# A change to a kernel

A Trainium2 kernel in raw Bass. Each change is traced through the code before it is run; then its result is given, and at the end why.

## The inputs

From the reference program:

~~~python
kernel_name = 'mk_flamingo_gated_d1_seqx_r4_b667d5'
~~~

The reference program's inputs, by name, type and shape:

~~~text
x: float32 [4, 512, 256]
ctx_1024: float32 [4, 1601, 256]
itok_BxS_0_511: int32 [4, 512]
g_xattn: float32 [1]
g_ffn: float32 [1]
L0_xattn_Wq: float32 [256, 256]
L0_xattn_Wkv: float32 [512, 256]
L0_xattn_Wo: float32 [256, 256]
L0_ffn_gate_w: float32 [8, 256]
L0_ffn_w1: float32 [8, 256, 1024]
L0_ffn_b1: float32 [8, 1024]
L0_ffn_w2: float32 [8, 1024, 256]
L0_ffn_b2: float32 [8, 256]
~~~

## The kernel

This version passes the check below. Parts that the changes do not touch are left out, as marked.

~~~python
from contextlib import ExitStack
import concourse.bass as bass
from concourse import mybir
P = 128
F32 = mybir.dt.float32
F16 = mybir.dt.float16
BF16 = mybir.dt.bfloat16
I32 = mybir.dt.int32
U8 = mybir.dt.uint8
U32 = mybir.dt.uint32
ALU = mybir.AluOpType
ACT = mybir.ActivationFunctionType
AX_X = mybir.AxisListType.X
HEADS, WIN, TOP_K = 16, 4, 2
EPS = 1e-5
MASKED = -3.0e38
X_SCALE, W_SCALE, H_SCALE = 64.0, 64.0, 4.0
def flamingo_layer(nc, x, ctx_in, seg, g_xattn, g_ffn, Wq, Wkv, Wo, gate_w, w1, b1, w2, b2, out):
    B, S, D = x.shape
    CTX = ctx_in.shape[1]
    E, _, F = w1.shape
    T = B * S // P
    TPB = S // P
    HD = D // HEADS
    KC = D // P
    FC = F // P
    NT = T * TOP_K + E - 1
    N_TOK = B * S
    CHUNKS = CTX // P
    UNITS = 4 * E
    UC = KC * F // 2
    assert TPB == 4 and KC == 2 and FC == 8 and T == 16 and UNITS == 2 * T and D == 256
    xd = nc.dram_tensor("tokens_split", (N_TOK + P, 2 * D), F16).ap()
    acc = nc.dram_tensor("rows_sum", (N_TOK + P, D), F32).ap()
    kvd = nc.dram_tensor("keys_values", (B * CTX, 2 * D), F32).ap()
# ... lines 36 to 45 left out
    with ExitStack() as ctx:
        def sb(name, shape, dt):
            return ctx.enter_context(nc.sbuf_tensor(name, shape, dt))
        def sem(name):
            return ctx.enter_context(nc.semaphore(name))
        w_parts = sb("w_parts", [P, UNITS + 2, 2, UC], F16)
        xs = sb("xs", [P, T, D], F32)
        sel = sb("sel", [P, 2, WIN, 2 * D], F32)
        seg16 = sb("seg16", [P, N_TOK], F16)
        onehot = sb("onehot", [P, 2, WIN, P], BF16)
        kv3 = sb("kv3", [P, 3, B, 2 * D], BF16)
        WqT = sb("WqT", [P, KC, D], F32)
        WoT = sb("WoT", [P, KC, D], F32)
# ... lines 59 to 62 left out
        b2_sb = sb("b2_sb", [E, D], F32)
# ... lines 64 to 72 left out
        ident16 = sb("ident16", [P, P], F16)
        before = sb("before", [P, P], F16)
        ones16 = sb("ones16", [P, P], F16)
        zeros = sb("zeros", [P, 2 * D], F16)
        iota_i = x2[:, 0:P].bitcast(I32)
        iota = sb("iota", [P, P], F32)
        part_i = sb("part_i", [P, WIN], I32)
        part = sb("part", [P, WIN], F32)
        tok_i = sb("tok_i", [P, T], I32)
        tok1 = sb("tok1", [P, T], F32)
        half = sb("half", [P, T], F32)
        segr_i = x2[0:T, P:2 * P].bitcast(I32)
        segr = xn[0:T, 0:P]
# ... lines 86 to 97 left out
        var2 = sb("var2", [P, 1], F32)
# ... lines 99 to 105 left out
        sel0 = sel[:, 0, :, :].rearrange("p j c -> p (j c)")
# ... lines 107 to 116 left out
        seg_i = last_places.bitcast(I32)
        kv_rest = [xsplit[:, :, :].rearrange("p a c -> p (a c)").bitcast(F32), sel0[:, 512:1024]]
        ctxT = [x2T, aT, xnT, sel0[:, 0:256].rearrange("p (k c) -> p k c", k=KC)]
        row_hot = sel[:, :, :, :].rearrange("p a j c -> p (a j c)").rearrange("p (n r) -> p n r", r=P)
        kv_words = kv3[:, :, :, :].rearrange("p a b c -> p (a b c)").bitcast(F32)
        col_val = kv_words[:, 0:2 * T * 2 * NT].rearrange("p (n a q) -> p n a q", a=2, q=NT)
        flat_x2T = x2T[:, :, :].rearrange("p k c -> p (k c)")
        flat_aT = aT[:, :, :].rearrange("p k c -> p (k c)")
        spare = seg16[:, :].bitcast(F32)
        def over(i, *dims, spare=spare):
            names = " ".join("abc"[:len(dims)])
            n = 1
            for d in dims:
                n *= d
            return spare[:, i:i + n].rearrange(f"p ({names}) -> p {names}", **dict(zip("abc", dims)))
# ... lines 132 to 154 left out
        r_si = over(32, 2, T, spare=flat_aT).bitcast(I32)
        r_qi = over(64, 2, T, spare=flat_aT).bitcast(I32)
        r_ri = over(96, 2, T, spare=flat_aT).bitcast(I32)
        r_q = over(128, 2, T, spare=flat_aT)
        r_r = over(160, 2, T, spare=flat_aT)
        r_w = sb("r_w", [P, 2, T], F32)
        r_comb = over(128, T, E, spare=xn[:, :])
        r_combT = last_places[0:E, :].bitcast(F32).rearrange("e (t p) -> e t p", p=P)
        pad_row = sb("pad_row", [P, 1], F32)
        l_empty = flat_x2T[:, 0 * NT:1 * NT]
        l_idx = flat_x2T[:, 1 * NT:2 * NT]
        slot_row = sb("slot_row", [P, NT], I32)
        slot_w = sb("slot_w", [P, NT], F32)
# ... lines 168 to 180 left out
        ps = ctx.enter_context(nc.psum_tensor("ps", [P, 8, 512], F32))
        ps_t = ps[:, 0, :]
        ps_q = ps[:, 1, :]
        ps_sel = ps[:, 2:6, :]
        ps_a = ps[:, 6, :]
        ps_o = ps[:, 7, :]
        ps_ctxT = [ps_t, ps_q, ps_o, ps_a]
        ps_x16 = ps[:, 0, :].bitcast(F16)
        ps_h = [ps[:, 1:3, :].rearrange("p a c -> p (a c)"), ps[:, 3:5, :].rearrange("p a c -> p (a c)")]
        ps_y = [ps[:, 5, :], ps[:, 6, :]]
        names = """unused x_in0 x_in1 x_in2 x_in3 seg_in wraw_in small_in ctx_in w_in0 w_in1 w_in2 w_in3 consts cast_consts
# ... lines 192 to 195 left out
            kprod scored masked topped shifted exped summed inverted prob_ok v_ok aT_ps aT_ok o_ps
            x1_ok stats2 aggr2 var2_ok rstd2_ok x2_ok x2hi_ok xsplit_ok xd_out0 xd_out1 x2T_ps x2T_ok logit_ps logit_ok
            w_scaled w_hi_ok0 w_hi_ok1 w_lo_ok0 w_lo_ok1 zero_out
            rt rt_exp rt_ps list_ps combT_ps combT_ok b2_ps acc_ok acc_out
            gcol_ok scol_ok gathered0 gathered1 xT_ps xT_ok h_ps silu_ok hhi_ok hlo_ok y_ps y_ok scattered out_done""".split()
        s = {n: sem(n) for n in names}
        block = ctx.enter_context(nc.Block())
        def wait(eng, name, value):
            if not isinstance(value, int) or value > 0:
                eng.wait_ge(s[name], value)
        def wait_apart(eng, name, value):
            wait(eng, name, value)
            if not isinstance(value, int):
                eng.sem_inc(s["unused"], 1)
        def half_count(t, parity):
            return 8 * (t - parity) + 16
        def attention_steps(eng, step, lead, lag):
            def fixed(t):
                step(t, t % 4, lambda d: 0 <= t + d < T)
            for t in range(-lead, 4):
                fixed(t)
            with eng.Fori(1, 3) as b:
                for k in range(4):
                    step(b * 4 + k, k, lambda d: True)
            for t in range(12, T + lag):
                fixed(t)
        def expert_steps(eng, step, lead, lag):
            def fixed(q):
                step(q, q % 2, lambda d: 0 <= q + d < NT)
            for q in range(-lead, 4):
                fixed(q)
            with eng.Fori(2, (NT - 4) // 2) as i:
                for k in range(2):
                    step(i * 2 + k, k, lambda d: True)
            for q in range((NT - 4) // 2 * 2, NT + lag):
                fixed(q)
        def at(v):
            return slice(v, v + 1) if isinstance(v, int) else bass.ds(v, 1)
        def tile_of(ap, v):
            return ap[:, at(v), :].rearrange("p o c -> p (o c)")
        def spread_mid(ap, n):
            return ap.rearrange("p (o c) -> p o c", o=1).to_broadcast([P, n, ap.shape[1]])
        def raw(u):
            return w_parts[:, at(u + 2), :, :].rearrange("p o a c -> p (o a c)").bitcast(F32)
        def part_of(u, a):
            return w_parts[:, at(u), a, :].rearrange("p o c -> p (o c)")
        def flag(eng):
            eng.wait_ge(s["seg_flag"], 1)
            return eng.value_load(general_i[0:1, 0:1], min_val=0, max_val=1)
        @block.sync
        def _(sp):
            sp.dma_start(segr_i[:, :], seg_tiles).then_inc(s["seg_in"], 16)
            sp.dma_start(seg_i, seg_row.to_broadcast([P, N_TOK])).then_inc(s["seg_in"], 16)
            sp.dma_start(wq_raw, Wq.rearrange("(o p) c -> p o c", p=P)).then_inc(s["wraw_in"], 16)
            sp.dma_start(wkv_raw, Wkv.rearrange("(o p) c -> p o c", p=P)).then_inc(s["wraw_in"], 16)
            sp.dma_start(wo_raw, Wo.rearrange("(o p) c -> p o c", p=P)).then_inc(s["wraw_in"], 16)
            sp.dma_start(ctx0, ctx_first).then_inc(s["ctx_in"], 16)
            sp.wait_ge(s["consts"], 6)
            sp.dma_start(xd[N_TOK:N_TOK + P, :], zeros[:, :]).then_inc(s["zero_out"], 16)
            sp.dma_start(acc[N_TOK:N_TOK + P, :], zeros[:, :].bitcast(F32)).then_inc(s["zero_out"], 16)
            def chunk(n, row):
                sp.dma_start(ctx_g, ctx_rows[bass.ds(row, P), :]).then_inc(s["g_ctx"], 16)
                sp.wait_ge(s["g_kv"], n + 1)
                sp.dma_start(kvd[bass.ds(row, P), :], kv_g).then_inc(s["g_stored"], 16)
                wait_apart(sp, "g_stored", n * 16 + 16)
            def weights_in(t, k):
                e = t // 2 if isinstance(t, int) else (t - k) // 2 + k // 2
                if k % 2 == 0:
                    src = w1_v[at(e), :, :, :].rearrange("o p k f -> p (o k) f")
                    shape = dict(k=KC)
                else:
                    src = w2_v[at(e), :, :, :].rearrange("o p c n -> p (o c) n")
                    shape = dict(k=FC)
                places = slice(2 * t + 2, 2 * t + 4) if isinstance(t, int) else bass.ds(t * 2 + 2, 2)
                dst = w_parts[:, places, :, :].rearrange("p u a c -> p (u a c)").bitcast(F32)\
                    .rearrange("p (k n) -> p k n", **shape)
                sp.dma_start(dst, src).then_inc(s[f"w_in{k}"], 16)
# ... lines 273 to 284 left out
            def step(t, k, live):
                if live(4):
                    wait_apart(sp, f"w_in{k}", (t - k) * 4 + 16)
                    weights_in(t + 4, k)
                if live(-2):
                    wait_apart(sp, "xsplit_ok", t - 1)
                    sp.dma_start(xd_v[at(t - 2), :, :].rearrange("o p d -> p (o d)"),
                                 xsplit[:, k % 2, :]).then_inc(s[f"xd_out{k % 2}"], 16)
            attention_steps(sp, step, 0, 2)
            for b in range(B):
                sp.wait_ge(s["acc_ok"], TPB * (b + 1))
                sp.dma_start(acc_v[:, TPB * b:TPB * b + TPB, :],
                             xs[:, TPB * b:TPB * b + TPB, :]).then_inc(s["acc_out"], 16)
            sp.wait_ge(s["scattered"], 16 * NT)
            sp.dma_start(out_rows, acc[0:N_TOK, :]).then_inc(s["out_done"], 16)
            sp.wait_ge(s["out_done"], 16)
            for n in range(2):
                sp.wait_ge(s[f"xd_out{n}"], 16 * T // 2)
            sp.wait_ge(s["zero_out"], 32)
        @block.gpsimd
        def _(pool):
# ... lines 306 to 318 left out
            pool.iota(iota_i[:, :], pattern=[[1, P]], base=0, channel_multiplier=0).then_inc(s["consts"], 1)
            pool.iota(part_i[:, :], pattern=[[1, WIN]], base=0, channel_multiplier=1).then_inc(s["consts"], 1)
            pool.iota(tok_i[:, :], pattern=[[P, T]], base=1, channel_multiplier=1).then_inc(s["consts"], 1)
            for b in range(B):
                pool.dma_start(xs[:, TPB * b:TPB * b + TPB, :], x_v[:, TPB * b:TPB * b + TPB, :])\
                    .then_inc(s[f"x_in{b}"], 16)
            pool.wait_ge(s["aggr1"], T)
            pool.tensor_scalar(rstd1[:, :], mv1[:, :, 1], EPS, None, ALU.add).then_inc(s["var1"], 1)
            pool.wait_ge(s["var1"], 1)
            pool.tensor_tensor(rstd1[:, :], rstd1[:, :], half[:, :], ALU.pow).then_inc(s["rstd1_ok"], 1)
            general = flag(pool)
            def step(t, k, live):
                if live(1):
                    with pool.If(general > 0):
                        pool.wait_ge(s["g_stored"], 16 * B * (CHUNKS + 1))
                        pool.wait_ge(s["setup"], 1)
                        wait(pool, "aT_ps", t)
                        for j in range(WIN):
                            pool.tensor_copy(win_col[:, j, :], win_i[:, at(t + 1), j]).then_inc(s["g_col"], 1)
                        wait_apart(pool, "g_col", t * WIN + 2 * WIN)
                        for j in range(WIN):
                            pool.indirect_dma_start(sel[:, (k + 1) % 2, j, :], None, kvd,
                                                    bass.IndirectOffsetOnAxis(win_col[:, j, :], 0))\
                                .then_inc(s["g_rows"], 16)
                        pool.wait_ge(s["g_rows"], t * 16 * WIN + 32 * WIN)
                        for j in range(WIN):
                            pool.sem_inc(s["sel_ok"], 1)
                if live(-2):
                    pool.wait_ge(s["x2hi_ok"], t - 1)
                    n = k % 2
                    pool.tensor_tensor(xsplit[:, n, D:2 * D], x2[:, :], xsplit[:, n, 0:D], ALU.subtract)\
                        .then_inc(s["xsplit_ok"], 1)
                if live(0):
                    pool.wait_ge(s["prob_ok"], t + 1)
                    v = sel[:, k % 2, :, D:2 * D].rearrange("p j (h d) -> p j h d", d=HD)
                    pr = prob[:, k % 2, :, :].rearrange("p j (h o) -> p j h o", o=1).to_broadcast([P, WIN, HEADS, HD])
                    pool.tensor_tensor(v, v, pr, ALU.mult).then_inc(s["v_ok"], 1)
                if live(-1):
                    n = (k + 1) % 2
                    wait_apart(pool, "aggr2", t)
                    pool.tensor_scalar(var2[:, :], mv2[:, n, 1:2], EPS, X_SCALE ** -2, ALU.add, ALU.mult).then_inc(s["var2_ok"], 1)
                    pool.wait_ge(s["var2_ok"], t)
                    pool.tensor_tensor(rstd2[:, n, :], var2[:, :], half[:, 0:1], ALU.pow)\
                        .then_inc(s["rstd2_ok"], 1)
                if live(0):
                    pool.wait_ge(s["w_scaled"], t + 1)
                    pool.tensor_tensor(part_of(t * 2 + 1, 1), raw(t * 2 + 1), part_of(t * 2 + 1, 0), ALU.subtract)\
                        .then_inc(s["w_lo_ok1"], 1)
            attention_steps(pool, step, 1, 2)
            for n in range(2):
                pool.wait_ge(s[f"xd_out{n}"], 16 * T // 2)
            pool.wait_ge(s["zero_out"], 32)
            pool.wait_ge(s["rt"], RT_LIST)
            def moe(q, k, live):
                if live(3):
                    n = (k + 1) % 2
                    wait(pool, f"gathered{n}", half_count(q + 1, n))
                    pool.tensor_copy(gcol[:, n, :], slot_row[:, at(q + 3)]).then_inc(s["gcol_ok"], 1)
                    wait(pool, "gcol_ok", q + 4)
                    wait_apart(pool, "xT_ps", q + 2)
                    pool.indirect_dma_start(xg[n], None, xd, bass.IndirectOffsetOnAxis(gcol[:, n, :], 0))\
                        .then_inc(s[f"gathered{n}"], 16)
                if live(-1):
                    n = (k + 1) % 2
                    if isinstance(q, int) and q == 1:
                        pool.wait_ge(s["acc_out"], 16 * B)
                    wait(pool, "scattered", q * 16 - 16)
                    pool.tensor_copy(scol[:, n, :], slot_row[:, at(q - 1)]).then_inc(s["scol_ok"], 1)
                    wait(pool, "scol_ok", q)
                    wait_apart(pool, "y_ok", q)
                    pool.indirect_dma_start(acc, bass.IndirectOffsetOnAxis(scol[:, n, :], 0), y_sb[n], None,
                                            compute_op=ALU.add).then_inc(s["scattered"], 16)
            expert_steps(pool, moe, 3, 1)
            pool.wait_ge(s["scattered"], 16 * NT)
        @block.scalar
        def _(act):
# ... lines 395 to 399 left out
            act.dma_start(gate_raw[:, :], gate_w).then_inc(s["small_in"], 16)
            act.dma_start(b2_sb[:, :], b2).then_inc(s["small_in"], 16)
            act.wait_ge(s["small_in"], 80)
            act.activation(tanh_g[:, :], gates[:, :], ACT.Tanh).then_inc(s["gates_t"], 1)
            act.wait_ge(s["ps_wT"], 1)
            act.activation(WqT[:, :, :].rearrange("p k c -> p (k c)"), ps_sel[:, 0, :], ACT.Copy).then_inc(s["wT"], 1)
            act.activation(WkvT[:, 0, :], ps_sel[:, 1, :], ACT.Copy).then_inc(s["wT"], 1)
            act.activation(WkvT[:, 1, :], ps_sel[:, 2, :], ACT.Copy).then_inc(s["wT"], 1)
            act.activation(WoT[:, :, :].rearrange("p k c -> p (k c)"), ps_sel[:, 3, :], ACT.Copy).then_inc(s["wT"], 1)
            act.wait_ge(s["ps_small"], 1)
            act.activation(gateT[:, :, :].rearrange("p k c -> p (k c)"), ps_a[:, 0:KC * E], ACT.Copy)\
                .then_inc(s["small_T"], 1)
            act.activation(b1T[:, :], ps_a[:, 64:64 + E * FC], ACT.Copy).then_inc(s["small_T"], 1)
            for b in range(B):
                act.wait_ge(s["ctxT_ps"], b + 1)
                act.activation(ctxT[b][:, :, :].rearrange("p k c -> p (k c)"), ps_ctxT[b][:, 0:256], ACT.Copy)\
                    .then_inc(s["ctxT_sb"], 1)
            for b in range(B + 1):
                if b < B:
                    act.wait_ge(s["kv_ps"], b + 1)
                    act.activation(kv3[:, 0, b, :], ps_sel[:, b, :], ACT.Copy).then_inc(s["kv_hi"], 1)
                if b > 0:
                    act.wait_ge(s["kv_r"], b)
                    act.activation(kv3[:, 1, b - 1, :], kv_rest[(b - 1) % 2], ACT.Copy).then_inc(s["kv_mid"], 1)
            general = flag(act)
            def chunk(n):
                act.wait_ge(s["g_ctxT_ps"], n + 1)
                act.activation(ctxT_g.rearrange("p k c -> p (k c)"), ps_t[:, 0:256], ACT.Copy).then_inc(s["g_ctxT"], 1)
                act.wait_ge(s["g_kv_ps"], n + 1)
                act.activation(kv_g, ps_sel[:, 0, :], ACT.Copy).then_inc(s["g_kv"], 1)
# ... lines 430 to 432 left out
            def step(t, k, live):
                if live(1):
                    act.wait_ge(s["xnT_ps"], t + 2)
                    wait(act, "q_ps", t + 1)
                    act.activation(xnT[:, :, :].rearrange("p k c -> p (k c)"), ps_t[:, 0:256], ACT.Copy)\
                        .then_inc(s["xnT_ok"], 1)
                if live(-1):
                    act.wait_ge(s["aT_ps"], t)
                    wait(act, "o_ps", t - 1)
                    act.activation(aT[:, :, :].rearrange("p k c -> p (k c)"), ps_a[:, 0:256], ACT.Copy)\
                        .then_inc(s["aT_ok"], 1)
                if live(0):
                    act.wait_ge(s[f"w_in{k}"], (t - k) * 4 + 16)
                    wait_apart(act, "w_lo_ok0", t)
                    act.activation(part_of(t * 2, 0), raw(t * 2), ACT.Copy, scale=W_SCALE).then_inc(s["w_hi_ok0"], 1)
                if live(-2):
                    act.wait_ge(s["x2T_ps"], t - 1)
                    wait(act, "logit_ps", t - 2)
                    act.activation(x2T[:, :, :].rearrange("p k c -> p (k c)"), ps_t[:, 256:512], ACT.Copy)\
                        .then_inc(s["x2T_ok"], 1)
                if live(0):
                    act.wait_ge(s["shifted"], t + 1)
                    act.activation(prob[:, k % 2, :, :].rearrange("p j h -> p (j h)"),
                                   score[:, k % 2, :, :].rearrange("p j h -> p (j h)"), ACT.Exp,
                                   scale=float(HD) ** -0.5).then_inc(s["exped"], 1)
                if live(1):
                    with act.If(general < 1):
                        wait(act, "aT_ps", t)
                        for j in range(WIN):
                            act.wait_ge(s["sel_ps"], t * WIN + (WIN + j + 1))
                            act.activation(sel[:, (k + 1) % 2, j, :], ps_sel[:, j, :], ACT.Copy)\
                                .then_inc(s["sel_ok"], 1)
                if live(-2):
                    act.wait_ge(s["logit_ps"], t - 1)
                    act.activation(tile_of(logit, t - 2), ps_a[:, 256:256 + E], ACT.Copy, scale=1.0 / X_SCALE)\
                        .then_inc(s["logit_ok"], 1)
                if live(0):
                    act.wait_ge(s[f"w_in{k}"], (t - k) * 4 + 16)
                    wait_apart(act, "w_lo_ok1", t)
                    act.activation(part_of(t * 2 + 1, 0), raw(t * 2 + 1), ACT.Copy, scale=W_SCALE)\
                        .then_inc(s["w_hi_ok1"], 1)
                    wait_apart(act, "w_hi_ok1", t + 1)
                    act.activation(raw(t * 2 + 1), raw(t * 2 + 1), ACT.Copy, scale=W_SCALE)\
                        .then_inc(s["w_scaled"], 1)
            attention_steps(act, step, 1, 2)
            act.wait_ge(s["rt"], RT_SHIFT)
            act.activation(r_ex[:, :, :], r_tmp[:, :, :], ACT.Exp).then_inc(s["rt_exp"], 1)
            for g in range(4):
                act.wait_ge(s["combT_ps"], g + 1)
                act.activation(r_combT[:, 4 * g:4 * g + 4, :].rearrange("e t p -> e (t p)"), ps_sel[0:E, g, :],
                               ACT.Copy).then_inc(s["combT_ok"], 1)
            def moe(q, k, live):
                if live(0):
                    e = act.value_load(tile_e[0:1, at(q)], min_val=0, max_val=E - 1)
                    biases = b1T[:, bass.ds(e * FC, FC)]
                    wait(act, "hlo_ok", q * 2 - 2)
                    for c in range(FC):
                        if c % 4 == 0:
                            act.wait_ge(s["h_ps"], q * 2 + (c // 4 + 1))
                        act.activation(h32[k][:, c * P:c * P + P], ps_h[k][:, c * P:c * P + P], ACT.Silu,
                                       bias=biases[:, c:c + 1], scale=1.0 / (X_SCALE * W_SCALE))\
                            .then_inc(s["silu_ok"], 1)
            act.wait_ge(s["rt"], RT_LIST)
            expert_steps(act, moe, 0, 0)
        @block.tensor
        def _(pe):
# ... lines 499 to 509 left out
            for c in range(KC):
                pe.transpose(ps_a[:, c * E:c * E + E], gate_raw[:, c * P:c * P + P], ident[0:E, 0:E])
            pe.transpose(ps_a[:, 64:64 + E * FC], b1_raw[:, :], ident[0:E * FC, 0:E * FC]).then_inc(s["ps_small"], 1)
            pe.wait_ge(s["seg_f"], 1)
            pe.wait_ge(s["wT"], 4)
            pe.transpose(ps_sel[:, 3, 0:T], segr[:, :], ident[0:T, 0:T]).then_inc(s["segt_ps"], 1)
            pe.wait_ge(s["ctx_in"], 16)
            pe.wait_ge(s["small_T"], 2)
# ... lines 518 to 529 left out
            def chunk(n):
                pe.wait_ge(s["g_ctx"], n * 16 + 16)
                for c in range(KC):
                    mm = pe.transpose(ps_t[:, P * c:P * c + P], ctx_g[:, c * P:c * P + P], ident[:, :])
                mm.then_inc(s["g_ctxT_ps"], 1)
                pe.wait_ge(s["g_ctxT"], n + 1)
                for c in range(KC):
                    mm = pe.matmul(ps_sel[:, 0, :], ctxT_g[:, c, :], WkvT[:, c, :], start=(c == 0), stop=(c == KC - 1))
                mm.then_inc(s["g_kv_ps"], 1)
# ... lines 539 to 600 left out
            def attention_pe():
                def fixed(t):
                    step(t, t % 4, lambda d: 0 <= t + d < T)
                for t in range(-1, 4):
                    fixed(t)
                with pe.Fori(1, 3) as b:
                    pe_batch[0] = b
                    for k in range(4):
                        step(b * 4 + k, k, lambda d: True)
                for t in range(12, T + 2):
                    fixed(t)
            attention_pe()
            pe.wait_ge(s["rt"], RT_PAIRS)
            m16 = r_m16[:, :, :].rearrange("p t e -> p (t e)")
            pe.matmul(ps_q[:, 0:P], before[:, :], m16, start=True, stop=True)
            pe.matmul(ps_q[:, P:2 * P], ones16[:, :], m16, start=True, stop=True).then_inc(s["rt_ps"], 1)
            pe.wait_ge(s["rt"], RT_COMB)
            for t in range(T):
                mm = pe.transpose(ps_sel[0:E, t // 4, (t % 4) * P:(t % 4) * P + P], r_comb[:, t, :], ident[:, :])
                if t % 4 == 3:
                    mm.then_inc(s["combT_ps"], 1)
            pe.wait_ge(s["rt"], RT_HOT)
            for n in range(2 * T):
                mm = pe.matmul(ps_o[:, 0:2 * NT], row_hot[:, n, :],
                               col_val[:, n, :, :].rearrange("p a q -> p (a q)"),
                               start=(n == 0), stop=(n == 2 * T - 1))
            mm.then_inc(s["list_ps"], 1)
            pe.wait_ge(s["combT_ok"], 4)
            for t in range(T):
                bank = ps_a if t % 2 == 0 else ps_t
                wait(pe, "acc_ok", t - 1)
                pe.matmul(bank[:, 0:D], r_combT[:, t, :], b2_sb[:, :], start=True, stop=True).then_inc(s["b2_ps"], 1)
            pe.wait_ge(s["w_lo_ok0"], T)
            pe.wait_ge(s["w_lo_ok1"], T)
            pe.wait_ge(s["acc_ok"], T)
            expert_of = [pe.alloc_register(f"expert_{n}") for n in range(2)]
            expert_before = [pe.alloc_register(f"expert_before_{n}") for n in range(2)]
            w_bytes = w_parts[:, :, :, :].rearrange("p u a c -> p (u a c)").bitcast(U8)
            def expert_byte(register):
                return pe.snap(pe.snap(register, min_val=0, max_val=E - 1) * (4 * 2 * UC * 2))
            def weights_at(first, unit, part, column, n):
                return w_bytes[:, bass.ds(first + (((unit * 2 + part) * UC + column) * 2), n * 2)].bitcast(F16)
            def moe(q, k, live):
                n = (k + 1) % 2
                if live(1):
                    if isinstance(q, int) and q == -1:
                        pe.reg_load(expert_of[n], tile_e[0:1, q + 1:q + 2])
                    up_first = expert_byte(expert_of[n])
                    pe.wait_ge(s["xT_ok"], q + 2)
                    wait(pe, "silu_ok", q * FC)
                if live(-1):
                    down_first = expert_byte(expert_before[n])
                    wait(pe, "y_ok", q - 2)
                for c in range(FC):
                    if live(1):
                        products = []
                        for kc in range(KC):
                            hi = weights_at(up_first, kc, 0, c * P, P)
                            lo = weights_at(up_first, kc, 1, c * P, P)
                            products += [(hi, xT[n][:, kc, :]), (hi, xT[n][:, KC + kc, :]), (lo, xT[n][:, kc, :])]
                        for i, (w, xx) in enumerate(products):
                            mm = pe.matmul(ps_h[n][:, c * P:c * P + P], w, xx, start=(i == 0),
                                           stop=(i == len(products) - 1))
                        if c % 4 == 3:
                            mm.then_inc(s["h_ps"], 1)
                    if live(-1):
                        if c % 4 == 0:
                            pe.wait_ge(s["hlo_ok"], q * 2 + (c // 4 - 1))
                        rhi = weights_at(down_first, KC + c // 4, 0, c % 4 * D, D)
                        rlo = weights_at(down_first, KC + c // 4, 1, c % 4 * D, D)
                        hi, lo = h_hi[n][:, c * P:c * P + P], h_lo[n][:, c * P:c * P + P]
                        pe.matmul(ps_y[n][:, 0:D], hi, rhi, start=(c == 0), stop=False)
                        pe.matmul(ps_y[n][:, 0:D], hi, rlo, start=False, stop=False)
                        mm = pe.matmul(ps_y[n][:, 0:D], lo, rhi, start=False, stop=(c == FC - 1))
                        if c == FC - 1:
                            mm.then_inc(s["y_ps"], 1)
                    if live(2) and c == FC // 2:
                        wait(pe, f"gathered{k}", half_count(q + 2, k))
                        wait(pe, "xT_ok", q + 2)
                        for h in range(4):
                            mm = pe.transpose(ps_x16[:, h * P:h * P + P], xg[k][:, h * P:h * P + P], ident16[:, :])
                        mm.then_inc(s["xT_ps"], 1)
                if k == 1:
                    for m in range(2):
                        if live(m):
                            pe.reg_mov(expert_before[(k + m) % 2], expert_of[(k + m) % 2])
                    if live(3):
                        both = slice(q + 2, q + 4) if isinstance(q, int) else bass.ds(q + 2, 2)
                        pe.reg_load([expert_of[1], expert_of[0]], tile_e[0:1, both])
            expert_steps(pe, moe, 2, 1)
        @block.vector
        def _(dve):
            v = nc.vector
            dve.wait_ge(s["consts"], 13)
            v.tensor_copy(ident16[:, :], ident[:, :]).then_inc(s["cast_consts"], 1)
            v.tensor_copy(iota[:, :], iota_i[:, :]).then_inc(s["cast_consts"], 1)
            v.tensor_copy(part[:, :], part_i[:, :]).then_inc(s["cast_consts"], 1)
            v.tensor_copy(tok1[:, :], tok_i[:, :]).then_inc(s["cast_consts"], 1)
            dve.wait_ge(s["cast_consts"], 4)
            v.tensor_scalar(pad_row[:, :], part[:, 0:1], float(N_TOK + 1), None, ALU.add).then_inc(s["cast_consts"], 1)
            dve.wait_ge(s["seg_in"], 32)
            v.tensor_copy(segr[:, :], segr_i[:, :]).then_inc(s["seg_f"], 1)
# ... lines 703 to 705 left out
            dve.wait_ge(s["seg_cast"], 2)
            v.tensor_scalar(general_i[:, :], seg_max[:, :], float(P), None, ALU.is_ge).then_inc(s["seg_flag"], 1)
            for b in range(B):
                dve.wait_ge(s[f"x_in{b}"], 16)
                for t in range(TPB * b, TPB * b + TPB):
                    v.bn_stats(st1[:, t, :], xs[:, t, :]).then_inc(s["stats1"], 1)
            for t in range(T):
                dve.wait_ge(s["stats1"], t + 1)
                v.bn_aggr(mv1[:, t, :], st1[:, t, :]).then_inc(s["aggr1"], 1)
            dve.wait_ge(s["segt_ps"], 1)
            v.tensor_copy(segt[:, :], ps_sel[:, 3, 0:T]).then_inc(s["seg_cast"], 1)
            dve.wait_ge(s["seg_cast"], 3)
            for j in range(WIN):
                v.tensor_scalar(mask[:, :, j], segt[:, :], float(j), MASKED, ALU.is_lt, ALU.mult)
                v.tensor_scalar(win_f[:, :, j], segt[:, :], float(-j), 0.0, ALU.add, ALU.max).then_inc(s["seg_cast"], 1)
            dve.wait_ge(s["seg_cast"], 3 + WIN)
            for b in range(B):
# ... lines 723 to 734 left out
                        .then_inc(s["kv_done"], 1)
            dve.wait_ge(s["rstd1_ok"], 1)
            dve.wait_ge(s["gates_t"], 1)
            general = flag(dve)
            def step(t, k, live):
                c, n = k % 2, (k + 1) % 2
                if live(-2):
# ... lines 742 to 747 left out
                if live(0):
                    keys = sel[:, c, :, 0:D]
                    dve.wait_ge(s["q_ps"], t + 1)
                    dve.wait_ge(s["sel_ok"], t * WIN + WIN)
                    v.tensor_tensor(keys, keys, spread_mid(ps_q[:, 0:D], WIN), ALU.mult).then_inc(s["kprod"], 1)
                if live(-2):
                    dve.wait_ge(s["x2_ok"], t - 1)
# ... lines 755 to 760 left out
                if live(0):
                    dve.wait_ge(s["scored"], t + 1)
                    m = tile_of(mask, t).rearrange("p (j o) -> p j o", o=1).to_broadcast([P, WIN, HEADS])
                    v.tensor_tensor(score[:, c, :, :], score[:, c, :, :], m, ALU.add).then_inc(s["masked"], 1)
                if live(0):
                    dve.wait_ge(s["masked"], t + 1)
# ... lines 767 to 811 left out
            done = [0]
            def link(ins):
                done[0] += 1
                ins.then_inc(s["rt"], 1)
                dve.wait_ge(s["rt"], done[0])
            def by_expert(ap):
                return ap.rearrange("p (t o) -> p t o", o=1).to_broadcast([P, T, E])
# ... lines 819 to 822 left out
            assert done[0] == RT_SHIFT
            dve.wait_ge(s["rt_exp"], 1)
            link(v.tensor_reduce(r_sum[:, :], r_ex[:, :, :], AX_X, ALU.add))
            link(v.reciprocal(r_rs[:, :], r_sum[:, :]))
# ... lines 827 to 846 left out
            link(ins)
            link(v.tensor_tensor(r_comb[:, :, :], r_ex[:, :, :], r_tmp[:, :, :], ALU.add))
            assert done[0] == RT_COMB
            dve.wait_ge(s["rt_ps"], 1)
            totals = ps_q[:, P:2 * P].rearrange("p (t e) -> p e t", e=E)
            link(v.tensor_copy(r_tot[:, :, :], totals))
            link(v.tensor_tensor_scan(r_inc[:, :, :].rearrange("p e t -> p (e t)"),
# ... lines 854 to 868 left out
            link(v.tensor_copy(r_si[:, :, :], r_slot[:, :, :]))
            v.tensor_scalar(r_qi[:, :, :], r_si[:, :, :], 7, None, ALU.logical_shift_right)
            link(v.tensor_scalar(r_ri[:, :, :], r_si[:, :, :], P - 1, None, ALU.bitwise_and))
            v.tensor_copy(r_q[:, :, :], r_qi[:, :, :])
            link(v.tensor_copy(r_r[:, :, :], r_ri[:, :, :]))
            link(v.tensor_scalar(r_w[:, :, :], r_w[:, :, :], 1.0 / (H_SCALE * W_SCALE), None, ALU.mult))
            dve.wait_ge(s["aT_ps"], T)
            r_all = r_r[:, :, :].rearrange("p a t -> p (a t)").rearrange("p (n o) -> p n o", o=1)
            q_all = r_q[:, :, :].rearrange("p a t -> p (a t)").rearrange("p (n o) -> p n o", o=1)
            w_all = r_w[:, :, :].rearrange("p a t -> p (a t)").rearrange("p (n o) -> p n o", o=1)
            v.tensor_tensor(row_hot, spread_mid(iota[:, :], 2 * T), r_all.to_broadcast([P, 2 * T, P]), ALU.is_equal)
            link(v.tensor_tensor(col_val[:, :, 0, :], spread_mid(iota[:, 0:NT], 2 * T),
                                 q_all.to_broadcast([P, 2 * T, NT]), ALU.is_equal))
            link(v.tensor_tensor(col_val[:, :, 1, :], col_val[:, :, 0, :], w_all.to_broadcast([P, 2 * T, NT]), ALU.mult))
            for a in range(2):
                half_val = col_val[:, T * a:T * a + T, 0, :]
                ins = v.tensor_tensor(half_val, half_val,
                                      tok1[:, :].rearrange("p (t o) -> p t o", o=1).to_broadcast([P, T, NT]), ALU.mult)
            link(ins)
            assert done[0] == RT_HOT
            tiles = iota[:, 0:NT].rearrange("p (q o) -> p q o", o=1).to_broadcast([P, NT, E])
            for n in range(2):
                dve.wait_ge(s[f"xd_out{n}"], 16 * T // 2)
            link(v.tensor_tensor(l_cmp[:, :, :], spread_mid(r_end[:, :], NT), tiles, ALU.is_le))
            link(v.tensor_reduce(l_e[:, :], l_cmp[:, :, :], AX_X, ALU.add))
            link(v.tensor_scalar(tile_e[:, :], l_e[:, :], float(E - 1), None, ALU.min))
            dve.wait_ge(s["list_ps"], 1)
            link(v.tensor_scalar(l_empty[:, :], ps_o[:, 0:NT], 0.5, pad_row[:, 0:1], ALU.is_lt, ALU.mult))
            link(v.tensor_scalar(l_idx[:, :], ps_o[:, 0:NT], -1.0, None, ALU.add))
            v.tensor_copy(slot_w[:, :], ps_o[:, NT:2 * NT])
            link(v.tensor_tensor(slot_row[:, :], l_idx[:, :], l_empty[:, :], ALU.add))
            assert done[0] == RT_LIST
            for t in range(T):
                dve.wait_ge(s["b2_ps"], t + 1)
                bank = ps_a if t % 2 == 0 else ps_t
                v.tensor_tensor(xs[:, t, :], bank[:, 0:D], xs[:, t, :], ALU.add).then_inc(s["acc_ok"], 1)
            def moe(q, k, live):
                if live(0):
                    for h in range(2):
                        cols = slice(512 * h, 512 * h + 512)
                        dve.wait_ge(s["silu_ok"], q * FC + 4 * (h + 1))
                        wait(dve, "y_ps", q - 1)
                        v.tensor_scalar(h_hi[k][:, cols], h32[k][:, cols], H_SCALE, None, ALU.mult)\
                            .then_inc(s["hhi_ok"], 1)
                        dve.wait_ge(s["hhi_ok"], q * 2 + (h + 1))
                        v.scalar_tensor_tensor(out=h_lo[k][:, cols], in0=h32[k][:, cols], scalar=H_SCALE,
                                               in1=h_hi[k][:, cols], op0=ALU.mult, op1=ALU.subtract)\
                            .then_inc(s["hlo_ok"], 1)
                if live(2):
                    dve.wait_ge(s["xT_ps"], q + 3)
                    wait(dve, "h_ps", q * 2 + 2)
                    v.tensor_copy(xT[k].rearrange("p a c -> p (a c)"), ps_x16[:, 0:512]).then_inc(s["xT_ok"], 1)
                if live(-1):
                    n = (k + 1) % 2
                    dve.wait_ge(s["y_ps"], q)
                    wait(dve, "scattered", q * 16 - 32)
                    v.tensor_scalar(y_sb[n], ps_y[n][:, 0:D], slot_w[:, at(q - 1)], None, ALU.mult)\
                        .then_inc(s["y_ok"], 1)
            expert_steps(dve, moe, 2, 1)
RT_SHIFT, RT_PAIRS, RT_COMB, RT_HOT, RT_LIST = 2, 10, 13, 35, 41
_INS = ["x", "ctx_1024", "itok_BxS_0_511", "g_xattn", "g_ffn", "L0_xattn_Wq", "L0_xattn_Wkv", "L0_xattn_Wo",
        "L0_ffn_gate_w", "L0_ffn_w1", "L0_ffn_b1", "L0_ffn_w2", "L0_ffn_b2"]
def kernel(**inputs):
    import numpy as _np
    import concourse.bacc as _bacc
    from concourse import mybir as _mybir
    from concourse.bass_utils import run_bass_kernel_spmd as _run
    nc = _bacc.Bacc("TRN2", target_bir_lowering=False, num_devices=1)
    arrays, args = {}, []
    for name in _INS:
        a = _np.ascontiguousarray(inputs[name])
        arrays[f"in_{name}"] = a
        args.append(nc.dram_tensor(f"in_{name}", a.shape, _mybir.dt.from_np(a.dtype), kind="ExternalInput").ap())
    shape = inputs["x"].shape
    args.append(nc.dram_tensor("out_0", shape, _mybir.dt.float32, kind="ExternalOutput").ap())
    flamingo_layer(nc, *args)
    r = _run(nc, [arrays], core_ids=[0])
    return r.results[0]["out_0"]
~~~

## The check

Each version is built for the chip and then run in the instruction-level simulator with its race detector on. The run must end, and the outputs must be finite and agree with the reference within bounds. A version can fail by a data race, a semaphore race, a deadlock, NaN or inf, wrong values, a read of memory that it has not written, or a refusal by the build. The simulator fills memory that was never written with NaN and refuses most reads of bytes that still belong to an earlier tile.

## Change 1, to the kernel above

~~~diff
--- before.py
+++ after.py
@@ -15,6 +15,7 @@
 EPS = 1e-5
 MASKED = -3.0e38
 X_SCALE, W_SCALE, H_SCALE = 64.0, 64.0, 4.0
+W_UNSCALE = 1.0 / (H_SCALE * W_SCALE) / W_SCALE
 def flamingo_layer(nc, x, ctx_in, seg, g_xattn, g_ffn, Wq, Wkv, Wo, gate_w, w1, b1, w2, b2, out):
     B, S, D = x.shape
     CTX = ctx_in.shape[1]
@@ -73,13 +74,14 @@
         ident16 = sb("ident16", [P, P], F16)
         before = sb("before", [P, P], F16)
         ones16 = sb("ones16", [P, P], F16)
-        zeros = sb("zeros", [P, 2 * D], F16)
+        zeros = onehot[:, 0, :, :].rearrange("p j r -> p (j r)").bitcast(F16)
         iota_i = x2[:, 0:P].bitcast(I32)
         iota = sb("iota", [P, P], F32)
+        iota16 = sb("iota16", [P, P], F16)
+        tok16 = sb("tok16", [P, T], F16)
         part_i = sb("part_i", [P, WIN], I32)
         part = sb("part", [P, WIN], F32)
         tok_i = sb("tok_i", [P, T], I32)
-        tok1 = sb("tok1", [P, T], F32)
         half = sb("half", [P, T], F32)
         segr_i = x2[0:T, P:2 * P].bitcast(I32)
         segr = xn[0:T, 0:P]
@@ -117,9 +119,11 @@
         seg_i = last_places.bitcast(I32)
         kv_rest = [xsplit[:, :, :].rearrange("p a c -> p (a c)").bitcast(F32), sel0[:, 512:1024]]
         ctxT = [x2T, aT, xnT, sel0[:, 0:256].rearrange("p (k c) -> p k c", k=KC)]
-        row_hot = sel[:, :, :, :].rearrange("p a j c -> p (a j c)").rearrange("p (n r) -> p n r", r=P)
+        row_hot = sel0.bitcast(F16).rearrange("p (n r) -> p n r", r=P)
         kv_words = kv3[:, :, :, :].rearrange("p a b c -> p (a b c)").bitcast(F32)
-        col_val = kv_words[:, 0:2 * T * 2 * NT].rearrange("p (n a q) -> p n a q", a=2, q=NT)
+        col_val = kv3[:, :, :, :].rearrange("p a b c -> p (a b c)").bitcast(F16)[:, 0:2 * T * 3 * NT]\
+            .rearrange("p (n i q) -> p n i q", i=3, q=NT)
+        b2_rows = [w[:, i, :] for w in (WqT, WoT) for i in range(2)]
         flat_x2T = x2T[:, :, :].rearrange("p k c -> p (k c)")
         flat_aT = aT[:, :, :].rearrange("p k c -> p (k c)")
         spare = seg16[:, :].bitcast(F32)
@@ -155,12 +159,12 @@
         r_si = over(32, 2, T, spare=flat_aT).bitcast(I32)
         r_qi = over(64, 2, T, spare=flat_aT).bitcast(I32)
         r_ri = over(96, 2, T, spare=flat_aT).bitcast(I32)
-        r_q = over(128, 2, T, spare=flat_aT)
-        r_r = over(160, 2, T, spare=flat_aT)
+        r_pair = flat_aT[:, 128:192].bitcast(F16).rearrange("p (v n) -> p v n", v=4)
         r_w = sb("r_w", [P, 2, T], F32)
         r_comb = over(128, T, E, spare=xn[:, :])
         r_combT = last_places[0:E, :].bitcast(F32).rearrange("e (t p) -> e t p", p=P)
         pad_row = sb("pad_row", [P, 1], F32)
+        l_w = flat_x2T[:, 3 * NT:4 * NT]
         l_empty = flat_x2T[:, 0 * NT:1 * NT]
         l_idx = flat_x2T[:, 1 * NT:2 * NT]
         slot_row = sb("slot_row", [P, NT], I32)
@@ -185,6 +189,7 @@
         ps_a = ps[:, 6, :]
         ps_o = ps[:, 7, :]
         ps_ctxT = [ps_t, ps_q, ps_o, ps_a]
+        b2_bank = [ps_a, ps_t, ps_sel[:, 0, :], ps_sel[:, 1, :]]
         ps_x16 = ps[:, 0, :].bitcast(F16)
         ps_h = [ps[:, 1:3, :].rearrange("p a c -> p (a c)"), ps[:, 3:5, :].rearrange("p a c -> p (a c)")]
         ps_y = [ps[:, 5, :], ps[:, 6, :]]
@@ -196,7 +201,7 @@
             kprod scored masked topped shifted exped summed inverted prob_ok v_ok aT_ps aT_ok o_ps
             x1_ok stats2 aggr2 var2_ok rstd2_ok x2_ok x2hi_ok xsplit_ok xd_out0 xd_out1 x2T_ps x2T_ok logit_ps logit_ok
             w_scaled w_hi_ok0 w_hi_ok1 w_lo_ok0 w_lo_ok1 zero_out
-            rt rt_exp rt_ps list_ps combT_ps combT_ok b2_ps acc_ok acc_out
+            rt rt_exp rt_ps list_ps combT_ps combT_ok b2_ps b2_rows_ok acc_ok acc_out
             gcol_ok scol_ok gathered0 gathered1 xT_ps xT_ok h_ps silu_ok hhi_ok hlo_ok y_ps y_ok scattered out_done""".split()
         s = {n: sem(n) for n in names}
         block = ctx.enter_context(nc.Block())
@@ -252,7 +257,7 @@
             sp.dma_start(ctx0, ctx_first).then_inc(s["ctx_in"], 16)
             sp.wait_ge(s["consts"], 6)
             sp.dma_start(xd[N_TOK:N_TOK + P, :], zeros[:, :]).then_inc(s["zero_out"], 16)
-            sp.dma_start(acc[N_TOK:N_TOK + P, :], zeros[:, :].bitcast(F32)).then_inc(s["zero_out"], 16)
+            sp.dma_start(acc[N_TOK:N_TOK + P, :], zeros.bitcast(F32)).then_inc(s["zero_out"], 16)
             def chunk(n, row):
                 sp.dma_start(ctx_g, ctx_rows[bass.ds(row, P), :]).then_inc(s["g_ctx"], 16)
                 sp.wait_ge(s["g_kv"], n + 1)
@@ -365,11 +370,19 @@
                     pool.tensor_tensor(part_of(t * 2 + 1, 1), raw(t * 2 + 1), part_of(t * 2 + 1, 0), ALU.subtract)\
                         .then_inc(s["w_lo_ok1"], 1)
             attention_steps(pool, step, 1, 2)
+            def add_b2(t):
+                pool.wait_ge(s["b2_rows_ok"], t + 1)
+                pool.tensor_tensor(xs[:, t, :], b2_rows[t % 4], xs[:, t, :], ALU.add).then_inc(s["acc_ok"], 1)
+            for t in range(T // 2):
+                add_b2(t)
             for n in range(2):
                 pool.wait_ge(s[f"xd_out{n}"], 16 * T // 2)
             pool.wait_ge(s["zero_out"], 32)
             pool.wait_ge(s["rt"], RT_LIST)
             def moe(q, k, live):
+                if isinstance(q, int) and q == 0:
+                    for t in range(T // 2, T):
+                        add_b2(t)
                 if live(3):
                     n = (k + 1) % 2
                     wait(pool, f"gathered{n}", half_count(q + 1, n))
@@ -477,10 +490,15 @@
             attention_steps(act, step, 1, 2)
             act.wait_ge(s["rt"], RT_SHIFT)
             act.activation(r_ex[:, :, :], r_tmp[:, :, :], ACT.Exp).then_inc(s["rt_exp"], 1)
+            act.activation(var2[:, :], half[:, 0:1], ACT.Silu).then_inc(s["unused"], 1)
             for g in range(4):
                 act.wait_ge(s["combT_ps"], g + 1)
                 act.activation(r_combT[:, 4 * g:4 * g + 4, :].rearrange("e t p -> e (t p)"), ps_sel[0:E, g, :],
                                ACT.Copy).then_inc(s["combT_ok"], 1)
+            for t in range(T):
+                act.wait_ge(s["b2_ps"], t + 1)
+                wait(act, "acc_ok", t - 3)
+                act.activation(b2_rows[t % 4], b2_bank[t % 4][:, 0:D], ACT.Copy).then_inc(s["b2_rows_ok"], 1)
             def moe(q, k, live):
                 if live(0):
                     e = act.value_load(tile_e[0:1, at(q)], min_val=0, max_val=E - 1)
@@ -619,20 +637,26 @@
                 mm = pe.transpose(ps_sel[0:E, t // 4, (t % 4) * P:(t % 4) * P + P], r_comb[:, t, :], ident[:, :])
                 if t % 4 == 3:
                     mm.then_inc(s["combT_ps"], 1)
-            pe.wait_ge(s["rt"], RT_HOT)
+            def b2_part(t):
+                if t < 4:
+                    pe.wait_ge(s["combT_ok"], 4)
+                wait(pe, "b2_rows_ok", t - 3)
+                pe.matmul(b2_bank[t % 4][:, 0:D], r_combT[:, t, :], b2_sb[:, :], start=True, stop=True)\
+                    .then_inc(s["b2_ps"], 1)
+            for t in range(T // 2):
+                b2_part(t)
             for n in range(2 * T):
-                mm = pe.matmul(ps_o[:, 0:2 * NT], row_hot[:, n, :],
-                               col_val[:, n, :, :].rearrange("p a q -> p (a q)"),
+                if n % T == 0:
+                    pe.wait_ge(s["rt"], RT_HOT + n // T)
+                mm = pe.matmul(ps_o[:, 0:3 * NT], row_hot[:, n, :],
+                               col_val[:, n, :, :].rearrange("p i q -> p (i q)"),
                                start=(n == 0), stop=(n == 2 * T - 1))
             mm.then_inc(s["list_ps"], 1)
-            pe.wait_ge(s["combT_ok"], 4)
-            for t in range(T):
-                bank = ps_a if t % 2 == 0 else ps_t
-                wait(pe, "acc_ok", t - 1)
-                pe.matmul(bank[:, 0:D], r_combT[:, t, :], b2_sb[:, :], start=True, stop=True).then_inc(s["b2_ps"], 1)
+            for t in range(T // 2, T):
+                b2_part(t)
             pe.wait_ge(s["w_lo_ok0"], T)
             pe.wait_ge(s["w_lo_ok1"], T)
-            pe.wait_ge(s["acc_ok"], T)
+            pe.wait_ge(s["b2_rows_ok"], T)
             expert_of = [pe.alloc_register(f"expert_{n}") for n in range(2)]
             expert_before = [pe.alloc_register(f"expert_before_{n}") for n in range(2)]
             w_bytes = w_parts[:, :, :, :].rearrange("p u a c -> p (u a c)").bitcast(U8)
@@ -695,8 +719,9 @@
             v.tensor_copy(ident16[:, :], ident[:, :]).then_inc(s["cast_consts"], 1)
             v.tensor_copy(iota[:, :], iota_i[:, :]).then_inc(s["cast_consts"], 1)
             v.tensor_copy(part[:, :], part_i[:, :]).then_inc(s["cast_consts"], 1)
-            v.tensor_copy(tok1[:, :], tok_i[:, :]).then_inc(s["cast_consts"], 1)
-            dve.wait_ge(s["cast_consts"], 4)
+            v.tensor_copy(tok16[:, :], tok_i[:, :]).then_inc(s["cast_consts"], 1)
+            v.tensor_copy(iota16[:, :], iota_i[:, :]).then_inc(s["cast_consts"], 1)
+            dve.wait_ge(s["cast_consts"], 5)
             v.tensor_scalar(pad_row[:, :], part[:, 0:1], float(N_TOK + 1), None, ALU.add).then_inc(s["cast_consts"], 1)
             dve.wait_ge(s["seg_in"], 32)
             v.tensor_copy(segr[:, :], segr_i[:, :]).then_inc(s["seg_f"], 1)
@@ -735,6 +760,7 @@
                         .then_inc(s["kv_done"], 1)
             dve.wait_ge(s["rstd1_ok"], 1)
             dve.wait_ge(s["gates_t"], 1)
+            dve.wait_ge(s["zero_out"], 32)
             general = flag(dve)
             def step(t, k, live):
                 c, n = k % 2, (k + 1) % 2
@@ -847,6 +873,10 @@
             link(ins)
             link(v.tensor_tensor(r_comb[:, :, :], r_ex[:, :, :], r_tmp[:, :, :], ALU.add))
             assert done[0] == RT_COMB
+            w_all = r_w[:, :, :].rearrange("p a t -> p (a t)")
+            link(v.tensor_scalar(w_all, w_all, W_SCALE, None, ALU.mult))
+            link(v.tensor_copy(r_pair[:, 2, :], w_all))
+            link(v.tensor_tensor(r_pair[:, 3, :], w_all, r_pair[:, 2, :], ALU.subtract))
             dve.wait_ge(s["rt_ps"], 1)
             totals = ps_q[:, P:2 * P].rearrange("p (t e) -> p e t", e=E)
             link(v.tensor_copy(r_tot[:, :, :], totals))
@@ -869,23 +899,22 @@
             link(v.tensor_copy(r_si[:, :, :], r_slot[:, :, :]))
             v.tensor_scalar(r_qi[:, :, :], r_si[:, :, :], 7, None, ALU.logical_shift_right)
             link(v.tensor_scalar(r_ri[:, :, :], r_si[:, :, :], P - 1, None, ALU.bitwise_and))
-            v.tensor_copy(r_q[:, :, :], r_qi[:, :, :])
-            link(v.tensor_copy(r_r[:, :, :], r_ri[:, :, :]))
-            link(v.tensor_scalar(r_w[:, :, :], r_w[:, :, :], 1.0 / (H_SCALE * W_SCALE), None, ALU.mult))
+            v.tensor_copy(r_pair[:, 0, :], r_qi[:, :, :].rearrange("p a t -> p (a t)"))
+            link(v.tensor_copy(r_pair[:, 1, :], r_ri[:, :, :].rearrange("p a t -> p (a t)")))
             dve.wait_ge(s["aT_ps"], T)
-            r_all = r_r[:, :, :].rearrange("p a t -> p (a t)").rearrange("p (n o) -> p n o", o=1)
-            q_all = r_q[:, :, :].rearrange("p a t -> p (a t)").rearrange("p (n o) -> p n o", o=1)
-            w_all = r_w[:, :, :].rearrange("p a t -> p (a t)").rearrange("p (n o) -> p n o", o=1)
-            v.tensor_tensor(row_hot, spread_mid(iota[:, :], 2 * T), r_all.to_broadcast([P, 2 * T, P]), ALU.is_equal)
-            link(v.tensor_tensor(col_val[:, :, 0, :], spread_mid(iota[:, 0:NT], 2 * T),
-                                 q_all.to_broadcast([P, 2 * T, NT]), ALU.is_equal))
-            link(v.tensor_tensor(col_val[:, :, 1, :], col_val[:, :, 0, :], w_all.to_broadcast([P, 2 * T, NT]), ALU.mult))
+            def over_tiles(value, n):
+                return value.rearrange("p (n o) -> p n o", o=1).to_broadcast([P, value.shape[1], n])
+            link(v.tensor_tensor(col_val[:, :, 0, :], spread_mid(iota16[:, 0:NT], 2 * T),
+                                 over_tiles(r_pair[:, 0, :], NT), ALU.is_equal))
+            v.tensor_tensor(col_val[:, :, 1, :], col_val[:, :, 0, :], over_tiles(r_pair[:, 2, :], NT), ALU.mult)
+            link(v.tensor_tensor(col_val[:, :, 2, :], col_val[:, :, 0, :], over_tiles(r_pair[:, 3, :], NT), ALU.mult))
             for a in range(2):
                 half_val = col_val[:, T * a:T * a + T, 0, :]
-                ins = v.tensor_tensor(half_val, half_val,
-                                      tok1[:, :].rearrange("p (t o) -> p t o", o=1).to_broadcast([P, T, NT]), ALU.mult)
-            link(ins)
-            assert done[0] == RT_HOT
+                v.tensor_tensor(half_val, half_val, over_tiles(tok16[:, :], NT), ALU.mult)
+            for a in range(2):
+                link(v.tensor_tensor(row_hot[:, T * a:T * a + T, :], spread_mid(iota16[:, :], T),
+                                     over_tiles(r_pair[:, 1, T * a:T * a + T], P), ALU.is_equal))
+                assert done[0] == RT_HOT + a
             tiles = iota[:, 0:NT].rearrange("p (q o) -> p q o", o=1).to_broadcast([P, NT, E])
             for n in range(2):
                 dve.wait_ge(s[f"xd_out{n}"], 16 * T // 2)
@@ -895,13 +924,11 @@
             dve.wait_ge(s["list_ps"], 1)
             link(v.tensor_scalar(l_empty[:, :], ps_o[:, 0:NT], 0.5, pad_row[:, 0:1], ALU.is_lt, ALU.mult))
             link(v.tensor_scalar(l_idx[:, :], ps_o[:, 0:NT], -1.0, None, ALU.add))
-            v.tensor_copy(slot_w[:, :], ps_o[:, NT:2 * NT])
+            v.tensor_scalar(l_w[:, :], ps_o[:, 2 * NT:3 * NT], W_UNSCALE, None, ALU.mult)
             link(v.tensor_tensor(slot_row[:, :], l_idx[:, :], l_empty[:, :], ALU.add))
+            link(v.scalar_tensor_tensor(out=slot_w[:, :], in0=ps_o[:, NT:2 * NT], scalar=W_UNSCALE,
+                                        in1=l_w[:, :], op0=ALU.mult, op1=ALU.add))
             assert done[0] == RT_LIST
-            for t in range(T):
-                dve.wait_ge(s["b2_ps"], t + 1)
-                bank = ps_a if t % 2 == 0 else ps_t
-                v.tensor_tensor(xs[:, t, :], bank[:, 0:D], xs[:, t, :], ALU.add).then_inc(s["acc_ok"], 1)
             def moe(q, k, live):
                 if live(0):
                     for h in range(2):
@@ -925,7 +952,7 @@
                     v.tensor_scalar(y_sb[n], ps_y[n][:, 0:D], slot_w[:, at(q - 1)], None, ALU.mult)\
                         .then_inc(s["y_ok"], 1)
             expert_steps(dve, moe, 2, 1)
-RT_SHIFT, RT_PAIRS, RT_COMB, RT_HOT, RT_LIST = 2, 10, 13, 35, 41
+RT_SHIFT, RT_PAIRS, RT_COMB, RT_HOT, RT_LIST = 2, 10, 13, 37, 45
 _INS = ["x", "ctx_1024", "itok_BxS_0_511", "g_xattn", "g_ffn", "L0_xattn_Wq", "L0_xattn_Wkv", "L0_xattn_Wo",
         "L0_ffn_gate_w", "L0_ffn_w1", "L0_ffn_b1", "L0_ffn_w2", "L0_ffn_b2"]
 def kernel(**inputs):
~~~

### Trace

1. The diff in order.
 - Constant `W_UNSCALE`.
 - `zeros` becomes an F16 view of `onehot[:, 0]`. New `iota16` and `tok16`; `tok1` goes.
 - `row_hot` is F16 over `sel0`. `col_val` is F16 over `kv3` with three planes. `b2_rows` are four views of WqT and WoT.
 - `r_pair` replaces `r_q`, `r_r`. `l_w` sits in flat_x2T. `b2_bank` is four PSUM banks (6, 0, 2, 3).
 - New semaphore `b2_rows_ok`.
 - Pool: `add_b2` for tiles 0-7 before the RT_LIST wait, tiles 8-15 at `q == 0` of its `moe`.
 - Scalar: a dummy Silu into `var2`, then a loop copying b2 banks to `b2_rows`.
 - Tensor: `b2_part` 0-7, the list matmuls in two halves, `b2_part` 8-15, then a wait on `b2_rows_ok`.
 - Vector: casts, a `zero_out` wait, split weights, new one-hots, `slot_w` from two planes; the b2 add loop goes.
 - RT_HOT 37, RT_LIST 45.

2. Shapes. UNITS = 4E = 2T = 32, so E = 8; NT = 32 + 7 = 39; N_TOK = 2048 and B = 4. `col_val` needs 32*3*39 = 3744 halves of the 3*4*512 = 6144 in kv3. `row_hot` needs 32*128 = 4096 halves, and sel0 holds 4*512 words = 4096 floats. `r_pair` takes 64 words = 128 halves = 4 by 32. `l_w` ends at 156 of 256. The list output is 117 columns, inside one 2 KiB bank. `zeros` is 4*128 = 512 halves = 2*D. All fit.

3. Can `tok16` hold the token numbers? They run 1 to 2048, and fp16 represents every integer to 2048. Tile indices 0-38 and rows 0-127 are exact too. Each weight is split into a high and a low fp16 half, summed in `slot_w`. The scale is consistent: times 64 before, divided by 4*64*64 after. Values close.

4. The `rt` counts. Formerly, RT_COMB 13 to RT_HOT 35 is 22 links; the printed tail held seven (si, ri, r_r, r_w, two col_val, half), so 15 others remain. Now 3 + 15 + si, ri, pair 1, col_val 0, col_val 2, first row_hot = 24, giving 37. Then second row_hot 38, three expert links 41, empty, idx, slot_row 44, slot_w 45. The constants agree.

5. Is `zeros` overwritten by one-hots before the DMA reads it? The printed GpSimd and Scalar steps write no `onehot`; Vector now has `dve.wait_ge(s["zero_out"], 32)` before its steps. The full count of two DMAs at 16 means both landed. The memset of `zeros` is in lines left out.

6. The dummy Silu writes `var2`. The last pool reader is the `ALU.pow` that increments `rstd2_ok`; Vector's normalisation, the logits and the `rt` chain to RT_SHIFT follow it. The printed dependency lines order the write after it; part of the Vector step is left out. Nothing waits on `unused`.

7. The b2 pipeline, first trips. Tensor, t = 0: waits `combT_ok` 4, writes bank 6, `b2_ps` = 1. Scalar: `act.wait_ge(s["b2_ps"], t + 1)` and `wait(act, "acc_ok", t - 3)`, the latter -3, so no wait; `b2_rows_ok` = 1. Pool: `add_b2(0)` gives `acc_ok` = 1. At t = 4 Tensor waits `b2_rows_ok` 1 before reusing bank 6, and Scalar waits `acc_ok` 1 before reusing row 0. Reuse of banks and rows is guarded. Tiles 0-7 finish: `acc_ok` = 8.

8. Does RT_LIST depend on the second half? Tensor does parts 0-7, then waits RT_HOT and RT_HOT + 1, which Vector reaches without b2, then `list_ps`. Vector reaches 45. So Pool passes `pool.wait_ge(s["rt"], RT_LIST)`.

9. Tensor parts 8-15: part 8 waits `b2_rows_ok` 5, part 15 waits 12. Scalar at t = 8..11 needs `acc_ok` 5..8, all available after Pool's first half. So Scalar reaches `b2_rows_ok` = 12, and Tensor issues all sixteen matmuls. Scalar at t = 12 then waits `acc_ok` 9. Only Pool's `add_b2(8)` supplies that, since the Vector loop with its increments is removed.

10. When does Pool reach `add_b2(8)`? `expert_steps(pool, moe, 3, 1)` runs q = -3, -2, -1, 0, and the added block requires `q == 0`. Walk the earlier trips through `if live(3)`:
 - q = -3: k = 1, n = 0, `half_count(-2, 0)` = 0, no wait; `gcol_ok` 1; `xT_ps` value -1, no wait. Gather tile 0.
 - q = -2: n = 1, `half_count(-1, 1)` = 0; `gcol_ok` 2; `xT_ps` value 0, no wait. Gather tile 1.
 - q = -1: n = 0, `half_count(0, 0)` = 16, met by tile 0's gather; `gcol_ok` 3; then `wait_apart(pool, "xT_ps", q + 2)` waits for `xT_ps` >= 1 before refilling xg[0].

11. Can `xT_ps` reach 1 while Pool stands at q = -1? Its increment is Tensor's `mm.then_inc(s["xT_ps"], 1)` under `live(2) and c == FC // 2`, first at q = -2 of Tensor's `moe`. Before that loop stands `pe.wait_ge(s["b2_rows_ok"], T)`, value 16. The count is 12 and the next increment is Scalar's t = 12, held on `acc_ok` 9.

12. The chain closes: Pool at q = -1 waits on Tensor's first transpose; Tensor waits on `b2_rows_ok` 16; Scalar, at 12, waits on `acc_ok` 9; Pool adds the ninth only at q = 0, behind its own wait. Could Tensor run the transpose ahead of the wait? The Trainium skill's TensorE page allows only LDWEIGHTS to be pulled ahead; matmuls, and a transpose is one, stay in program order. No other engine raises `acc_ok` or `b2_rows_ok`. The cycle is the same for any routing, because q runs over fixed tiles.

13. Remaining places. `b2_bank` 2 and 3 share banks with combT; `combT_ok` 4 covers that before part 0. `ps_o` holds only the list sum during that time. The rows in WqT and WoT are rewritten after the `rt` chain behind attention. `row_hot` over sel0 and `col_val` over kv3 follow `dve.wait_ge(s["aT_ps"], T)`, past the attention readers. GpSimd's add reads and writes SBUF only, since `b2_rows` are SBUF copies, so its PSUM ban is respected. The new F16 products have the same shape on both inputs. No earlier fault is found in printed lines.

14. Ranking: the four-wait cycle of step 12 is certain on every schedule and comes after all the orderings that closed. The forecast is a hang with Pool at q = -1, Tensor at `b2_rows_ok` 16 and Scalar at `acc_ok` 9; the output DMA never gets its `scattered` count.

Verdict before the run: it deadlocks (chance of passing: 3 in 100).

### Result

The version deadlocked.

~~~text
DeadlockException: Deadlock detected!
simulate(): machine quiescent with 12 timeline(s) still parked — deadlock:
  Core 0: PL waits for PE, PE waits for ACT, ACT waits for PL.
  The program has branches, so an instruction said to be still to come may never run.
  Core 0: PL is stuck at I-1136 (RegisterMove, just before kernel.py:392): xT_ps (Sem198) is 0 and must be >= 1. PE I-3820 (Matmult, kernel.py:705) would add 1, but comes 4 instructions after I-3816, where PE is stuck; 10 more instructions would add to it.
  Core 0: PE is stuck at I-3816 (EventSemaphore, just before kernel.py:705): b2_rows_ok (Sem191) is 12 and must be >= 16. ACT I-2104 (Activation, kernel.py:501) would add 1, but ACT is stuck at it; 3 more instructions would add to it.
  Core 0: ACT is stuck at I-2104 (Activation, kernel.py:501): acc_ok (Sem192) is 8 and must be >= 9. PL I-1139 (TensorTensor, kernel.py:375) would
~~~

## Trying a fix

Step 12 already found this cycle. Pool holds at `xT_ps` 0 of 1, Tensor at `b2_rows_ok` 12 of 16 and Scalar at `acc_ok` 8 of 9. The second `add_b2` group must precede Pool's first positive `xT_ps` wait, at q = -1; there both early gathers still go first.

~~~diff
--- before.py
+++ after.py
@@ -381,5 +381,5 @@
             pool.wait_ge(s["rt"], RT_LIST)
             def moe(q, k, live):
-                if isinstance(q, int) and q == 0:
+                if isinstance(q, int) and q == -1:
                     for t in range(T // 2, T):
                         add_b2(t)
~~~

At q = -1 Pool now adds tile 8 before its `xT_ps` wait. `b2_rows_ok` is already 12, so tiles 8 to 11 raise `acc_ok` to 12. That releases Scalar's copies 12 to 15, then Tensor at 16, then the first transpose. No count or buffer changes. The risk is a hidden second fault: storage in left-out lines that shares the row buffers with the expert loop, or a numerical slip in the new lists. The printed orderings make that unlikely. Chance of passing: 88 in 100.

The patched version passed the check.

The run confirms that the cycle is gone and that nothing hidden behind it fails the check; the patched version was not run on a chip. The patch cures the fault and keeps the whole change. It orders a little more than the cycle requires: only tiles 8 to 11 must precede the third gather, since Scalar's last copy needs `acc_ok` 12, but tiles 12 to 15 now precede it too.

## Why change 1 failed

The deciding rule comes from the code: each engine's stream holds at an unmet semaphore wait, so work that another engine needs must not stand behind a wait that can be met only after that work is done. Before the change Vector added all sixteen tiles in its own loop before its `moe`, so no `acc_ok` increment stood behind Pool's gathers. A chip would hang too, since these are the kernel's own semaphores; not run on a chip.

The trace in hindsight. Steps 9 to 12 decided it, and the message confirms them. Recounted, the walk of step 10 holds: the `xT_ps` values for q = -3, -2, -1 are -1, 0 and 1. The `rt` sums 37 and 45 hold as well, though 13 of the 15 other links that step 4 infers stand in lines left out. Two figures are wrong, without touching the verdict. Step 2 gives `sel0` as 4*512 words = 4096 floats; it is 2048 words, or 4096 halves, which `row_hot` fills exactly. Step 14 speaks of a four-wait cycle; the cycle has three waits, on `xT_ps`, `b2_rows_ok` and `acc_ok`. Step 6 rests partly on the left-out Vector step, and step 5 on a memset that is left out. Their doubts, and the fp16 split of step 3, are settled for the simulator by the patched version, which keeps those lines.

To carry over. When work moves to another engine, check that nothing ahead of it in that engine's stream waits on something that itself needs the moved work; where it moves into a software-pipelined loop, walk the prologue trips too.
